# A change to a kernel

A Trainium2 kernel in raw Bass. Each change is traced through the code before it is run; then its result is given, and at the end why.

## The reference

~~~python
import numpy as np
import jax
import jax.numpy as jnp
def _softmax(x, axis=-1):
    return jax.nn.softmax(x, axis=axis)
def _gelu(x):
    return jax.nn.gelu(x, approximate=True)
def _silu(x):
    return jax.nn.silu(x)
def _sigmoid(x):
    return jax.nn.sigmoid(x)
def _layernorm(x, axis=-1, eps=1e-05):
    m = jnp.mean(x, axis=axis, keepdims=True)
    v = jnp.var(x, axis=axis, keepdims=True)
    return (x - m) / jnp.sqrt(v + eps)
def _scatter_add(tgt, idx, src, axis=0):
    return tgt.at[idx].add(src)
def _segment_sum(src, seg, n):
    return jax.ops.segment_sum(src, seg, n)
kernel_name = 'mk_macaron_d1_jaxref_r8_1eaaf5'
def setup_inputs(seed: int=0):
    np.random.seed(seed)
    _w = jnp.asarray
    def _L0_attn_setup():
        import jax, jax.numpy as jnp
        import numpy as np
        key = jax.random.key(seed)
        ks = jax.random.split(key, 5)
        Bsz, T, d = (8, 256, 128)
        x = jax.random.normal(ks[0], (Bsz, T, d), dtype=jnp.float32)
        W_in = jax.random.normal(ks[1], (d, d), dtype=jnp.float32) * (1.0 / np.sqrt(d))
        b_in = jnp.zeros((d,), dtype=jnp.float32)
        log_A = -jnp.ones((d,), dtype=jnp.float32)
        B_vec = jax.random.normal(ks[2], (d,), dtype=jnp.float32) * 0.05
        C = jax.random.normal(ks[3], (d, d), dtype=jnp.float32) * 0.05
        D = jnp.zeros((d,), dtype=jnp.float32)
        return {'x': x, 'W_in': W_in, 'b_in': b_in, 'log_A': log_A, 'B_vec': B_vec, 'C': C, 'D': D}
    _L0_attn_in = _L0_attn_setup()
    def _L0_ffn_setup():
        import jax, jax.numpy as jnp
        import numpy as np
        NUM_EXPERTS = 8
        EXPERT_CAPACITY = 2.0
        key = jax.random.key(seed)
        k1, k2, k3, k4 = jax.random.split(key, 4)
        B, T, C, H, E = (4, 512, 128, 512, NUM_EXPERTS)
        x = jax.random.normal(k1, (B, T, C), jnp.float32)
        gate_w = jax.random.normal(k2, (C, E), jnp.float32) * 0.02
        w1 = jax.random.normal(k3, (E, C, H), jnp.float32) * 0.02
        w2 = jax.random.normal(k4, (E, H, C), jnp.float32) * 0.02
        return {'x': x, 'gate_w': gate_w, 'w1': w1, 'w2': w2}
    _L0_ffn_in = _L0_ffn_setup()
    _d = {'L0_attn_x': _L0_attn_in['x'], 'L0_attn_W_in': _L0_attn_in['W_in'], 'L0_attn_b_in': _L0_attn_in['b_in'], 'L0_attn_log_A': _L0_attn_in['log_A'], 'L0_attn_B_vec': _L0_attn_in['B_vec'], 'L0_attn_C': _L0_attn_in['C'], 'L0_attn_D': _L0_attn_in['D'], 'L0_ffn_gate_w': _L0_ffn_in['gate_w'], 'L0_ffn_w1': _L0_ffn_in['w1'], 'L0_ffn_w2': _L0_ffn_in['w2']}
    _x0 = _d['L0_attn_x']
    _d['L0_attn_x'] = jax.random.normal(jax.random.fold_in(jax.random.key(seed), 1), (16, 256, 128), dtype=_x0.dtype)
    del _x0
    return _d
def reference(L0_attn_x, L0_attn_W_in, L0_attn_b_in, L0_attn_log_A, L0_attn_B_vec, L0_attn_C, L0_attn_D, L0_ffn_gate_w, L0_ffn_w1, L0_ffn_w2):
    def _L0_attn_ref(x, W_in, b_in, log_A, B_vec, C, D):
        import jax, jax.numpy as jnp
        import numpy as np
        u = jnp.einsum('btd,de->bte', x, W_in) + b_in
        A = -jnp.exp(log_A)
        b = u * B_vec
        a = jnp.broadcast_to(A, b.shape)
        def combine(e1, e2):
            a1, b1 = e1
            a2, b2 = e2
            return (a1 * a2, b1 * a2 + b2)
        _, h_seq = jax.lax.associative_scan(combine, (a, b), axis=1)
        y = jnp.einsum('bts,sd->btd', h_seq, C)
        return y + x * D
    def _L0_ffn_ref(x, gate_w, w1, w2):
        import jax, jax.numpy as jnp
        import numpy as np
        NUM_EXPERTS = 8
        EXPERT_CAPACITY = 2.0
        B, T, C = x.shape
        E = gate_w.shape[1]
        cap = int(EXPERT_CAPACITY * T / E)
        scores = jnp.einsum('BTC,CE->BTE', x, gate_w)
        probs = jax.nn.softmax(scores, axis=-1)
        probs_et = jnp.transpose(probs, (0, 2, 1))
        top_p, top_idx = jax.lax.top_k(probs_et, cap)
        xin = jnp.take_along_axis(x[:, None, :, :], top_idx[..., None], axis=2)
        h = jax.nn.gelu(jnp.einsum('BElC,ECH->BElH', xin, w1), approximate=False)
        y = jnp.einsum('BElH,EHC->BElC', h, w2)
        y = y * top_p[..., None]
        b_idx = jnp.arange(B)[:, None, None]
        out = jnp.zeros((B, T, C), x.dtype).at[b_idx, top_idx].add(y)
        return out
    x = L0_attn_x
    x = x + 0.5 * _L0_ffn_ref(_layernorm(x, axis=-1), L0_ffn_gate_w, L0_ffn_w1, L0_ffn_w2)
    x = x + _L0_attn_ref(_layernorm(x, axis=-1), L0_attn_W_in, L0_attn_b_in, L0_attn_log_A, L0_attn_B_vec, L0_attn_C, L0_attn_D)
    x = x + 0.5 * _L0_ffn_ref(_layernorm(x, axis=-1), L0_ffn_gate_w, L0_ffn_w1, L0_ffn_w2)
    return x
_drawn_inputs = setup_inputs
def setup_inputs(seed=0):
    import zlib
    import numpy as np
    out = dict(_drawn_inputs(seed))
    spreads = {'L0_attn_b_in': (0.0, 2.0), 'L0_attn_log_A': (-1.0, 0.6), 'L0_attn_D': (0.0, 0.1)}
    factors = {'L0_ffn_gate_w': 5.288, 'L0_ffn_w1': 4.719, 'L0_ffn_w2': 4.641}
    for name, (base, spread) in spreads.items():
        noise = np.random.default_rng([zlib.crc32(name.encode()), seed]).standard_normal(out[name].shape)
        drawn = base * np.exp(spread * noise) if base else spread * noise
        out[name] = jnp.asarray(drawn.astype(out[name].dtype))
    for name, factor in factors.items():
        out[name] = (out[name] * factor).astype(out[name].dtype)
    return out
~~~

## The kernel

This version passes the check below. Parts that the changes do not touch are left out, as marked.

~~~python
import numpy as np
from contextlib import ExitStack, contextmanager
import concourse.bass as bass
from concourse import mybir
FP32 = mybir.dt.float32
FP16 = mybir.dt.float16
INT32 = mybir.dt.int32
UINT32 = mybir.dt.uint32
ALU = mybir.AluOpType
ACT = mybir.ActivationFunctionType
AX = mybir.AxisListType
RED = bass.bass_isa.ReduceOp
class Chain:
    def __init__(self, eng, sem):
        self.eng, self.sem = eng, sem
        self.base, self.local, self.offset = 0, 0, 0
    def signal(self, instruction):
        instruction.then_inc(self.sem, 1)
        self.local += 1
    def wait(self):
        self.eng.wait_ge(self.sem, self.offset + self.base + self.local)
    def link(self, instruction):
        self.signal(instruction)
        self.wait()
    @contextmanager
    def loop(self, start, end, links):
        self.base, self.local = self.base + self.local, 0
        with self.eng.Fori(start, end) as i:
            self.offset = i * links
            self.base -= start * links
            yield i
            assert self.local == links, (self.local, links)
            self.base += start * links
        self.base, self.local, self.offset = self.base + (end - start) * links, 0, 0
def macaron_kernel(nc, x_d, w_in_d, b_in_d, log_a_d, b_vec_d, c_d, d_d, gate_d, w1_d, w2_d, out_d):
    B, T, C = x_d.shape
    E, _, H = w1_d.shape
    P = 128
    TH = T // P
    CAP = 2 * T // E
    HB = B // 2
    NPH = 4
    NCH = 4
    CB = HB // NCH
    CT = CB * TH
    HT = HB * TH
    PAIRS = E // 2
    HC = H // P
    UNITS = 2 * PAIRS * 2
    SLOTS = HB * CAP
    ROUNDS = CAP // 8
    assert C == P and SLOTS == 512 and 2 * CAP == P and HC == 4 and NCH == PAIRS
    EPS = 1e-5
    LN_SCALE = 2.0 ** 10
    GATE_TOP = 2.0 ** 13
    W_TOP = 2.0 ** 15
    H_SCALE = 2.0 ** -4
    Y_SCALE = 2.0 ** -15
    H_CREDIT = 4
    O_CREDIT = 4
    EXP_BITS = 0x7F800000
# ... lines 62 to 64 left out
    with ctx:
        def sb(name, shape, dt=FP32):
            return ctx.enter_context(nc.sbuf_tensor(name, shape, dt))
        def sem(name):
            return ctx.enter_context(nc.semaphore(name))
        x = sb("x", [P, B * TH, C])
        w1f = sb("w1f", [P, E, H])
        w2f = sb("w2f", [P, E, HC, C])
# ... lines 73 to 85 left out
        decay = sb("decay", [P, T])
        ident = sb("ident", [P, P])
        ident16 = sb("ident16", [P, P], FP16)
        iota = sb("iota", [P, T], FP16)
        half_neg = sb("half_neg", [P, HT])
        amax = sb("amax", [P, 4])
        amax_all = sb("amax_all", [P, 4])
        pow2 = sb("pow2", [P, 4])
        scale = sb("scale", [P, 4])
        gelu_scale = sb("gelu_scale", [P, 1])
        h_scale = sb("h_scale", [P, 1])
        exp_scale = sb("exp_scale", [P, 1])
        out_scale = sb("out_scale", [P, 1])
        stats = sb("stats", [P, NCH, CT, 6])
        mv = sb("mv", [P, NCH, CT, 2])
        var_eps = sb("var_eps", [P, NCH, CT])
        rstd = sb("rstd", [P, NCH, CT])
        stats_a = sb("stats_a", [P, HT, 6])
        mv_a = sb("mv_a", [P, HT, 2])
        var_eps_a = sb("var_eps_a", [P, HT])
        rstd_a = sb("rstd_a", [P, HT])
        carrier = sb("carrier", [P, 1])
        act_spare = sb("act_spare", [P, 1])
        zf = sb("zf", [P, CT, C])
        xn = sb("xn", [P, 2, HT, C], FP16)
        xt = sb("xt", [P, 2, CT, 2, P], FP16)
        za = sb("za", [P, CT, C])
        zd = sb("zd", [P, CT, C])
        zt = sb("zt", [P, CT * P])
        bt = sb("bt", [P, CT * P])
        hseq = sb("hseq", [P, CT * P])
        smax = sb("smax", [P, HT])
        sdiff = sb("sdiff", [P, HT, E])
        sexp = sb("sexp", [P, HT, E])
        ssum = sb("ssum", [P, HT])
        srec = sb("srec", [P, HT])
        xo = sb("xo", [P, O_CREDIT, TH, C])
        probs = sb("probs", [P, HT, E])
        RW = HB * E
        ranked = sb("ranked", [RW, T])
        top = sb("top", [RW, CAP])
        idx = sb("idx", [RW, CAP], UINT32)
        top2 = sb("top2", [RW, 2, CAP])
        idx2 = sb("idx2", [RW, 2, CAP])
        idx_s = sb("idx_s", [P, PAIRS, HB])
        top_s = sb("top_s", [P, PAIRS, HB])
        onehot = sb("onehot", [P, HB, PAIRS, T], FP16)
        onehot_t = sb("onehot_t", [P, 2, TH, PAIRS * P], FP16)
        xin = sb("xin", [P, 2, E, HB, CAP], FP16)
        hs = sb("hs", [P, 4, 2, 2 * SLOTS], FP16)
        yt = sb("yt", [P, HB, 2, CAP])
        yf = sb("yf", [P, 2, 4, C])
        ys = sb("ys", [P, 2, HB, PAIRS, C], FP16)
        ps = ctx.enter_context(nc.psum_tensor("ps", [P, 8, 512], FP32))
        Y_BANK, TY_BANK, SIDE_BANK, SCORE_BANK = 4, 5, 6, 7
        FINAL_BANKS = [0, 1, 2, 3, SIDE_BANK, SCORE_BANK, 0, 1]
        side = ps[:, SIDE_BANK, :]
        xt_banks = [ps[:, bank, :].bitcast(FP16).rearrange("p (t s c) -> p t s c", t=CT, s=2) for bank in (TY_BANK, Y_BANK)]
        gram = ps[:, 0, 0:C]
        score = ps[:, SCORE_BANK, 0:HT * E].rearrange("p (h b e) -> p h b e", h=TH, e=E)
        x_in = [sem(f"x_in{k}") for k in range(NCH + 1)]
        gate_in, w1_in, w2_in, att_in = sem("gate_in"), sem("w1_in"), sem("w2_in"), sem("att_in")
        consts = sem("consts")
        gate_max, gate_shared, gate_scaled = sem("gate_max"), sem("gate_shared"), sem("gate_scaled")
        w1_squares, w2_gram, w2_squares = sem("w1_squares"), sem("w2_gram"), sem("w2_squares")
        w_shared, w_scaled = sem("w_shared"), sem("w_scaled")
        w_high, w1_split, w2_split = sem("w_high"), sem("w1_split"), sem("w2_split")
        gate_high, gate_split = sem("gate_high"), sem("gate_split")
        loga_exp = sem("loga_exp")
        dve_chain, act_chain, pool_chain = sem("dve_chain"), sem("act_chain"), sem("pool_chain")
        ln_var, ln_rstd, xn_high = sem("ln_var"), sem("ln_rstd"), sem("xn_high")
        xn_ready, xn_last = sem("xn_ready"), sem("xn_last")
        xt_ready, xt_copied, scored = sem("xt_ready"), sem("xt_copied"), sem("scored")
        sdiff_ready, sexp_ready, probs_ready = sem("sdiff_ready"), sem("sexp_ready"), sem("probs_ready")
        pt_turned, topk_ready, topk_turned = sem("pt_turned"), sem("topk_ready"), sem("topk_turned")
        onehot_ready, turned, turned_copied = sem("onehot_ready"), sem("turned"), sem("turned_copied")
        gathered, high_copied, low_copied = sem("gathered"), sem("high_copied"), sem("low_copied")
# ... lines 163 to 171 left out
        CREDIT = 2
        def tiles_of(half, i):
            return bass.ds(half * HT + i * CT, CT) if not isinstance(i, int) else slice(half * HT + i * CT, half * HT + (i + 1) * CT)
        def at(i, n):
            return bass.ds(i, n) if not isinstance(i, int) else slice(i, i + n)
        def att_part(part):
            return slice(0, CT) if part == 0 else slice(CT, HT)
        block = ctx.enter_context(nc.Block())
        @block.sync
        def _(sp):
# ... lines 182 to 191 left out
            sp.dma_start(c_mat[:, :], c_d).then_inc(att_in, 16)
            sp.dma_start(d_row[:, :], d_d.rearrange("(a c) -> a c", a=1).broadcast_to([P, C])).then_inc(att_in, 16)
            for dst, src in ((b_in, b_in_d), (b_vec, b_vec_d), (log_a, log_a_d)):
                sp.dma_start(dst[:, :], src.rearrange("(c a) -> c a", a=1)).then_inc(att_in, 16)
            for k in range(2):
                sp.wait_ge(x_updated, O_CREDIT + 2 * HB + (k + 1) * HB // 2)
# ... lines 198 to 204 left out
        def _(pool):
            chain = Chain(pool, pool_chain)
            chain.link(nc.gpsimd.memset(ident[:, :], 0.0))
            chain.link(nc.gpsimd.affine_select(out=ident[:, :], in_=ident[:, :], compare_op=ALU.not_equal,
                                               fill=1.0, base=0, pattern=[[-1, P]], channel_multiplier=1))
            nc.gpsimd.tensor_copy(ident16[:, :], ident[:, :]).then_inc(consts, 1)
            nc.gpsimd.memset(half_neg[:, :], -0.5).then_inc(consts, 1)
            nc.gpsimd.iota(iota[:, :], pattern=[[1, T]], base=0, channel_multiplier=0,
                           allow_small_or_imprecise_dtypes=True).then_inc(consts, 1)
            pool.wait_ge(consts, 3)
            def ffn_rstd(c, k=0):
                pool.wait_ge(ln_var, c + 1)
                nc.gpsimd.tensor_tensor(rstd[:, k, :], var_eps[:, k, :], half_neg[:, 0:CT], ALU.pow).then_inc(ln_rstd, 1)
            def att_rstd_pool(p, part):
                pool.wait_ge(att_var, (p - 1) * 2 + part + 1)
                t = att_part(part)
                nc.gpsimd.tensor_tensor(rstd_a[:, t], var_eps_a[:, t], half_neg[:, t], ALU.pow).then_inc(att_rstd, 1)
            def att_skip(a, half, i):
                pool.wait_ge(z_ready, a + 1)
                if not (isinstance(a, int) and a == 0):
                    pool.wait_ge(xd_added, a)
                tiles = tiles_of(half, i)
                chain.link(nc.gpsimd.tensor_tensor(zd[:, :, :], za[:, :, :],
                                                   d_row[:, :].unsqueeze(1).broadcast_to([P, CT, C]), ALU.mult))
                nc.gpsimd.tensor_tensor(x[:, tiles, :], x[:, tiles, :], zd[:, :, :], ALU.add).then_inc(xd_added, 1)
            def xn_part(c, i, z=zf):
                pool.wait_ge(xn_high, c + 1)
                hi, lo = (xn[:, part, at(i * CT, CT), :] for part in range(2))
                nc.gpsimd.tensor_tensor(lo, z[:, :, :], hi, ALU.subtract).then_inc(xn_ready, 1)
            def y_low(p, i):
                for g in range(2):
                    pool.wait_ge(y_high, (p * PAIRS + i) * 2 + g + 1)
                    hi, lo = (ys[:, part, 4 * g:4 * g + 4, at(i, 1), :] for part in range(2))
                    nc.gpsimd.tensor_tensor(lo, yf[:, g, :, :].unsqueeze(2), hi, ALU.subtract).then_inc(y_split, 1)
            def x_update(p, b, k):
                pool.wait_ge(o_copied, O_CREDIT + p * HB + b + 1)
                xs = x[:, at((p % 2) * HT + b * TH, TH), :]
                nc.gpsimd.tensor_tensor(xs, xs, xo[:, k, :, :], ALU.add).then_inc(x_updated, 1)
            pool.nop().then_inc(y_split, CREDIT)
            pool.nop().then_inc(x_updated, O_CREDIT)
            pool.wait_ge(gate_max, 1)
            nc.gpsimd.partition_all_reduce(amax_all[:, 2:3], amax[:, 2:3], P, RED.max).then_inc(gate_shared, 1)
            for i in range(NCH):
                ffn_rstd(i, i)
# ... lines 249 to 251 left out
            for k, squares in enumerate((w1_squares, w2_squares)):
                pool.wait_ge(squares, 1)
                nc.gpsimd.partition_all_reduce(amax_all[:, k:k + 1], amax[:, k:k + 1], P, RED.add).then_inc(w_shared, 1)
            pool.wait_ge(w_high, 1)
            nc.gpsimd.tensor_tensor(w1s[:, 1, :, :], w1f[:, :, :], w1s[:, 0, :, :], ALU.subtract).then_inc(w1_split, 1)
            pool.wait_ge(w_high, 2)
            nc.gpsimd.tensor_tensor(w2s[:, 1, :, :, :], w2f[:, :, :, :], w2s[:, 0, :, :, :], ALU.subtract).then_inc(w2_split, 1)
            for p in range(NPH):
                half, nxt = p - 1, (p + 1) * NCH
# ... lines 261 to 280 left out
        def _(act):
            chain = Chain(act, act_chain)
            def tables(function):
                nc.scalar.activation(act_spare[:, :], half_neg[:, 0:1], function)
            def xt_copy(c, k=0):
                act.wait_ge(xt_ready, c + 1)
                nc.scalar.copy(xt[:, k, :, :, :], xt_banks[k]).then_inc(xt_copied, 1)
            def zt_copy(a):
                act.wait_ge(zt_ready, a + 1)
                nc.scalar.copy(zt[:, :], side).then_inc(zt_copied, 1)
            def bt_make(a):
                act.wait_ge(u_ready, a + 1)
                if not (isinstance(a, int) and a == 0):
                    act.wait_ge(hseq_ready, a)
                nc.scalar.activation(bt[:, :], side, ACT.Identity, bias=b_times_b[:, :],
                                     scale=b_vec[:, :]).then_inc(bt_ready, 1)
            def softmax_exp(ph):
                act.wait_ge(sdiff_ready, ph + 1)
                nc.scalar.activation(sexp[:, :, :], sdiff[:, :, :], ACT.Exp, scale=exp_scale[:, :]).then_inc(sexp_ready, 1)
            def turned_copy(p, b, k):
                act.wait_ge(turned, p * HB + b + 1)
                if not (p == 0 and isinstance(b, int) and b < 2):
                    act.wait_ge(gathered, p * HB + b - 1)
                nc.scalar.copy(onehot_t[:, k, :, :].rearrange("p h s -> p (h s)"),
                               ps[:, Y_BANK + k, :].bitcast(FP16)).then_inc(turned_copied, 1)
            def high_copy(p, b, k):
                act.wait_ge(gathered, p * HB + b + 1)
                nc.scalar.copy(xin[:, 0, :, at(b, 1), :],
                               ps[:, 2 * k, :].rearrange("p (e o s) -> p e o s", e=E, o=1)).then_inc(high_copied, 1)
            def gelu(p, i, u):
                n = p * UNITS + i * 4 + u
                act.wait_ge(up_done, n + 1)
                act.wait_ge(h_low, n + 1)
                nc.scalar.activation(hf[:, u, :], ps[:, 2 * (u % 2):2 * (u % 2) + 2, :].rearrange("p a b -> p (a b)"),
                                     ACT.Gelu, scale=gelu_scale[:, :]).then_inc(gelu_done, 1)
            def high(p, i, u):
                n = p * UNITS + i * 4 + u
                if u in act_high[p]:
                    act.wait_ge(gelu_done, CREDIT + n + 1)
                    nc.scalar.activation(hs[:, u, 0, :], hf[:, u, :], ACT.Copy, scale=h_scale[:, :]).then_inc(h_high, 1)
            def y_high_copy(p, i):
                for g in range(2):
                    act.wait_ge(y_weighed, CREDIT + (p * PAIRS + i) * 2 + g + 1)
                    nc.scalar.copy(ys[:, 0, 4 * g:4 * g + 4, at(i, 1), :], yf[:, g, :, :].unsqueeze(2)).then_inc(y_high, 1)
            def y_copy(p, i, k):
                act.wait_ge(down_done, p * E + i * 2 + k + 1)
                nc.scalar.copy(yt[:, :, k, :], ps[:, Y_BANK, :].rearrange("p (b s) -> p b s", b=HB)).then_inc(y_copied, 1)
            def o_copy(p, b, k):
                act.wait_ge(scattered, p * HB + b + 1)
                act.wait_ge(x_updated, p * HB + b + 1)
                nc.scalar.activation(xo[:, k, :, :], ps[:, k, 0:TH * C].rearrange("p (h c) -> p h c", h=TH), ACT.Copy,
                                     scale=out_scale[:, :]).then_inc(o_copied, 1)
# ... lines 333 to 407 left out
        def _(dve):
            chain = Chain(dve, dve_chain)
            link = chain.link
            def carry():
                nc.vector.tensor_scalar(carrier[:, :], half_neg[:, 0:1], 1.0, None, ALU.mult)
            def statistics(tile, st):
                for t in range(st.shape[1]):
                    last = nc.vector.bn_stats(st[:, t, :], x[:, tile + t, :])
                link(last)
            def variance(st, m, ve, ready, scale=1.0):
                for t in range(st.shape[1]):
                    last = nc.vector.bn_aggr(m[:, t, :], st[:, t, :])
                link(last)
                nc.vector.tensor_scalar(ve, m[:, :, 1], EPS, scale, ALU.add, ALU.mult).then_inc(ready, 1)
            def normalise(half, i, m, r, z, first=0):
                for t in range(CT):
                    last = nc.vector.tensor_scalar(z[:, t, :], x[:, half * HT + i * CT + t, :], m[:, at(first + t, 1), 0],
                                                   r[:, at(first + t, 1)], ALU.subtract, ALU.mult)
                return last
            def ffn_stats(half, i, k=0):
                statistics(half * HT + i * CT, stats[:, k])
            def ffn_var(k=0):
                variance(stats[:, k], mv[:, k], var_eps[:, k, :], ln_var, LN_SCALE ** -2)
            def ffn_norm(c, half, i, k=0, z=zf, p=0):
                dve.wait_ge(ln_rstd, c + 1)
                if not isinstance(c, int):
                    dve.wait_ge(xn_ready, NCH + p * (NCH - 1) + i)
                elif c >= NCH:
                    dve.wait_ge(xn_ready, NCH + (p + 1) * (NCH - 1))
                elif c >= 2:
                    dve.wait_ge(xn_ready, c - 1)
                link(normalise(half, i, mv[:, k], rstd[:, k, :], z))
                nc.vector.tensor_copy(xn[:, 0, at(i * CT, CT), :], z[:, :, :]).then_inc(xn_high, 1)
            def xn_low(p, i):
                dve.wait_ge(xn_high, (p + 2) * NCH)
                hi, lo = (xn[:, part, i * CT:(i + 1) * CT, :] for part in range(2))
                nc.vector.tensor_tensor(lo, zf[:, :, :], hi, ALU.subtract).then_inc(xn_last, 1)
                dve.wait_ge(xn_last, p + 1)
            def att_stats(half, part):
                t = att_part(part)
                statistics(half * HT + t.start, stats_a[:, t])
                variance(stats_a[:, t], mv_a[:, t], var_eps_a[:, t], att_var)
            def att_norm(a, half, i):
                if isinstance(i, int):
                    dve.wait_ge(att_rstd, half * 2 + 1)
                else:
                    dve.wait_ge(att_rstd, half * 2 + 2)
                if not (isinstance(a, int) and a == 0):
                    dve.wait_ge(xd_added, a)
                    dve.wait_ge(zt_ready, a)
                normalise(half, i, mv_a, rstd_a, za, i * CT).then_inc(z_ready, 1)
            def scan_constants():
                dve.wait_ge(loga_exp, 1)
                link(nc.vector.memset(decay[:, :], -1.0))
                nc.vector.tensor_scalar(b_times_b[:, :], b_in[:, :], b_vec[:, :], None, ALU.mult)
                link(nc.vector.tensor_scalar(decay[:, :], decay[:, :], exp_a[:, :], None, ALU.mult))
            def att_scan(a):
                dve.wait_ge(bt_ready, a + 1)
                for b in range(CB):
                    rows = slice(b * T, (b + 1) * T)
                    last = nc.vector.tensor_tensor_scan(hseq[:, rows], decay[:, :], bt[:, rows], 0.0, ALU.mult, ALU.add)
                last.then_inc(hseq_ready, 1)
            def att_add(a, half, i):
                dve.wait_ge(v_ready, a + 1)
                dve.wait_ge(xd_added, a + 1)
                xs = x[:, tiles_of(half, i), :]
                nc.vector.tensor_tensor(xs, side.rearrange("p (t c) -> p t c", t=CT), xs, ALU.add).then_inc(v_added, 1)
            def softmax_diff(ph):
                dve.wait_ge(scored, (ph + 1) * NCH)
                sc = score.rearrange("p h b e -> p (h b) e")
                link(nc.vector.tensor_reduce(smax[:, :], sc, AX.X, ALU.max))
                nc.vector.tensor_tensor(sdiff[:, :, :], sc, smax[:, :].unsqueeze(2).broadcast_to([P, HT, E]),
                                        ALU.subtract).then_inc(sdiff_ready, 1)
            def softmax_probs(ph):
                dve.wait_ge(sexp_ready, ph + 1)
                link(nc.vector.tensor_reduce(ssum[:, :], sexp[:, :, :], AX.X, ALU.add))
                link(nc.vector.reciprocal(srec[:, :], ssum[:, :]))
                nc.vector.tensor_tensor(probs[:, :, :], sexp[:, :, :], srec[:, :].unsqueeze(2).broadcast_to([P, HT, E]),
                                        ALU.mult).then_inc(probs_ready, 1)
            def topk(ph, meanwhile={}):
                dve.wait_ge(pt_turned, ph + 1)
                link(nc.vector.tensor_copy(ranked[:, :], side[0:RW, 0:T]))
                def keep(r):
                    cols = slice(8 * r, 8 * r + 8)
                    nc.vector.tensor_copy(idx2[:, :, cols], idx[:, cols].unsqueeze(1).broadcast_to([RW, 2, 8]))
                    return nc.vector.tensor_scalar(top2[:, :, cols], top[:, cols].unsqueeze(1).broadcast_to([RW, 2, 8]),
                                                   Y_SCALE, None, ALU.mult)
                for r in range(ROUNDS):
                    best = top[:, 8 * r:8 * r + 8]
                    chain.signal(nc.vector.max(best, ranked[:, :]))
                    if r > 0:
                        keep(r - 1)
                    chain.wait()
                    found = nc.vector.max_index(idx[:, 8 * r:8 * r + 8], best, ranked[:, :])
                    if r in meanwhile:
                        meanwhile[r]()
                    if r < ROUNDS - 1:
                        found = nc.vector.match_replace(ranked[:, :], best, ranked[:, :], -1.0)
                    link(found)
                keep(ROUNDS - 1).then_inc(topk_ready, 1)
                dve.wait_ge(topk_turned, ph + 1)
                for dst, at0 in ((idx_s, 0), (top_s, RW)):
                    src = side[:, at0:at0 + RW].rearrange("p (b q o) -> p o q b", q=PAIRS, o=2)
                    for par in range(2):
                        rows = slice(par * CAP, (par + 1) * CAP)
                        last = nc.vector.tensor_copy(dst[rows, :, :], src[rows, par, :, :])
                link(last)
            def build(p, b):
                for q in range(PAIRS):
                    last = nc.vector.tensor_scalar(onehot[:, at(b, 1), q, :], iota[:, :].unsqueeze(1),
                                                   idx_s[:, q, at(b, 1)], None, ALU.is_equal)
                last.then_inc(onehot_ready, 1)
            def low_copy(p, b, k):
                dve.wait_ge(gathered, p * HB + b + 1)
                nc.vector.tensor_scalar(xin[:, 1, :, at(b, 1), :],
                                        ps[:, 2 * k + 1, :].rearrange("p (e o s) -> p e o s", e=E, o=1),
                                        1.0, None, ALU.mult).then_inc(low_copied, 1)
            def h_parts(p, i, u):
                n = p * UNITS + i * 4 + u
                if u not in act_high[p]:
                    dve.wait_ge(gelu_done, CREDIT + n + 1)
                    link(nc.vector.tensor_scalar(hs[:, u, 0, :], hf[:, u, :], h_scale[:, :], None, ALU.mult))
                else:
                    dve.wait_ge(h_high, highs[p] + i * len(act_high[p]) + act_high[p].index(u) + 1)
                nc.vector.scalar_tensor_tensor(hs[:, u, 1, :], hf[:, u, :], h_scale[:, :], hs[:, u, 0, :],
                                               ALU.mult, ALU.subtract).then_inc(h_low, 1)
            def y_weigh(p, i, g, bank=TY_BANK):
                n = (p * PAIRS + i) * 2 + g
                dve.wait_ge(y_turned, n + 1)
                dve.wait_ge(y_split, n + 1)
                nc.vector.tensor_tensor(yf[:, g, :, :], ps[:, bank, :].rearrange("p (b c) -> p b c", b=4),
                                        top_s[:, at(i, 1), 4 * g:4 * g + 4].rearrange("p o b -> p (o b)").unsqueeze(2).broadcast_to([P, 4, C]),
                                        ALU.mult).then_inc(y_weighed, 1)
            def y_low_final(p, g):
                dve.wait_ge(y_high, (p * PAIRS + PAIRS - 1) * 2 + g + 1)
                hi, lo = (ys[:, part, 4 * g:4 * g + 4, PAIRS - 1, :] for part in range(2))
                nc.vector.tensor_tensor(lo, yf[:, g, :, :], hi, ALU.subtract).then_inc(y_final, 1)
            def x_update_final(p, b):
                dve.wait_ge(scattered, p * HB + b + 1)
                xs = x[:, (p % 2) * HT + b * TH:(p % 2) * HT + (b + 1) * TH, :]
                nc.vector.scalar_tensor_tensor(xs, ps[:, FINAL_BANKS[b], 0:TH * C].rearrange("p (h c) -> p h c", h=TH),
                                               out_scale[:, :], xs, ALU.mult, ALU.add).then_inc(x_final, 1)
            dve.nop().then_inc(low_copied, CREDIT)
            dve.nop().then_inc(h_low, H_CREDIT)
            dve.nop().then_inc(y_weighed, CREDIT)
            def pow2_scale(cols):
                link(nc.vector.tensor_scalar(pow2[:, cols].bitcast(INT32), amax_all[:, cols].bitcast(INT32),
                                             EXP_BITS, None, ALU.bitwise_and))
                link(nc.vector.tensor_scalar(pow2[:, cols], pow2[:, cols], 2.0 ** -60, None, ALU.max))
                link(nc.vector.reciprocal(scale[:, cols], pow2[:, cols]))
                link(nc.vector.tensor_scalar(scale[:, cols], scale[:, cols], GATE_TOP, None, ALU.mult))
            dve.wait_ge(gate_in, 16)
            nc.vector.tensor_reduce(amax[:, 2:3], gwf[:, :], AX.X, ALU.max, apply_absolute_value=True).then_inc(gate_max, 1)
            dve.wait_ge(gate_shared, 1)
            pow2_scale(slice(2, 3))
            nc.vector.tensor_scalar(exp_scale[:, :], pow2[:, 2:3], 1.0 / (GATE_TOP * LN_SCALE), None, ALU.mult).then_inc(gate_scaled, 1)
            def weight_scale(k):
                dve.wait_ge(w_shared, k + 1)
                w, pw, sc = amax_all[:, k:k + 1], pow2[:, k:k + 1], scale[:, k:k + 1]
                link(nc.vector.tensor_scalar(w, w, 2.0 ** -100, 2.0 ** 100, ALU.max, ALU.min))
                link(nc.vector.tensor_scalar(pw.bitcast(INT32), w.bitcast(INT32), 1, EXP_BITS,
                                             ALU.logical_shift_right, ALU.bitwise_and))
                link(nc.vector.tensor_scalar(pw, pw, 2.0 ** 64, None, ALU.mult))
                link(nc.vector.reciprocal(sc, pw))
                link(nc.vector.tensor_scalar(sc, sc, W_TOP, None, ALU.mult))
                if k == 0:
                    nc.vector.tensor_scalar(h_scale[:, :], sc, H_SCALE, None, ALU.mult)
                    nc.vector.tensor_scalar(gelu_scale[:, :], pw, 1.0 / (W_TOP * LN_SCALE), None, ALU.mult).then_inc(w_scaled, 1)
                else:
                    link(nc.vector.tensor_scalar(out_scale[:, :], pow2[:, 0:1], pw, None, ALU.mult))
                    nc.vector.tensor_scalar(out_scale[:, :], out_scale[:, :], 0.5 / (W_TOP * W_TOP * H_SCALE * Y_SCALE),
                                            None, ALU.mult).then_inc(w_scaled, 1)
            def w2_square_sum():
                dve.wait_ge(w2_gram, 1)
                link(nc.vector.tensor_tensor(hseq[:, 0:C], gram, ident[:, :], ALU.mult))
                nc.vector.tensor_reduce(amax[:, 1:2], hseq[:, 0:C], AX.X, ALU.add).then_inc(w2_squares, 1)
            def first_norm(i):
                ffn_norm(i, 0, i, i, za if i % 2 else zf)
            for i in range(NCH):
                dve.wait_ge(x_in[i], 16)
                ffn_stats(0, i, i)
                ffn_var(i)
                if i == 1:
                    dve.wait_ge(gate_high, 1)
                    nc.vector.scalar_tensor_tensor(gws[:, 1, :], gwf[:, :], scale[:, 2:3], gws[:, 0, :],
                                                   ALU.mult, ALU.subtract).then_inc(gate_split, 1)
                if i >= 1:
                    first_norm(i - 1)
# ... lines 596 to 601 left out
            for p in range(NPH):
# ... lines 603 to 636 left out
                h_parts(p, 0, 2)
                with chain.loop(0, PAIRS - 1, (4 - len(act_high[p])) + 3 * with_ffn) as i:
                    if with_att:
                        att_norm(att + i + 1, half, i + 1)
# ... lines 641 to 664 left out
                if with_ffn:
                    softmax_probs(p + 1)
                    topk(p + 1, {0: lambda: y_weigh(p, PAIRS - 1, 0), 1: lambda: y_weigh(p, PAIRS - 1, 1, Y_BANK)})
                else:
                    y_weigh(p, PAIRS - 1, 0)
                    y_weigh(p, PAIRS - 1, 1, Y_BANK)
# ... lines 671 to 674 left out
                if with_ffn:
                    dve.wait_ge(x_updated, O_CREDIT + (p + 1) * HB)
        @block.tensor
        def _(pe):
            def att_turn(a):
                pe.wait_ge(z_ready, a + 1)
                for t in range(CT):
                    last = nc.tensor.transpose(side[:, t * P:(t + 1) * P], za[:, t, :], ident[:, :])
                last.then_inc(zt_ready, 1)
            def att_in_proj(a):
                pe.wait_ge(zt_copied, a + 1)
                nc.tensor.matmul(side, w_in[:, :], zt[:, :], start=True, stop=True).then_inc(u_ready, 1)
            def att_out_proj(a):
                pe.wait_ge(hseq_ready, a + 1)
                for t in range(CT):
                    last = nc.tensor.matmul(side[:, t * P:(t + 1) * P], hseq[:, t * P:(t + 1) * P], c_mat[:, :],
                                            start=True, stop=True)
                last.then_inc(v_ready, 1)
            def xn_turn(c, i, k=0, p=0):
                if isinstance(i, int) and c >= NCH:
                    pe.wait_ge(xn_last, c // NCH)
                elif isinstance(i, int):
                    pe.wait_ge(xn_ready, c + 1)
                else:
                    pe.wait_ge(xn_ready, NCH + p * (NCH - 1) + i + 1)
                if not (isinstance(c, int) and c < NCH):
                    pe.wait_ge(y_weighed, CREDIT + 2 * (c - NCH))
                for t in range(CT):
                    for part in range(2):
                        last = nc.tensor.transpose(xt_banks[k][:, t, part, :], xn[:, part, i * CT + t, :], ident16[:, :])
                last.then_inc(xt_ready, 1)
            def scores(c, i, buf=0):
                pe.wait_ge(xt_copied, c + 1)
                for t in range(CT):
                    dst = score[:, t % TH, i * CB + t // TH, :]
                    for k, (a, b) in enumerate(((0, 0), (0, 1), (1, 0))):
                        last = nc.tensor.matmul(dst, xt[:, buf, t, a, :], gws[:, b, :], start=(k == 0), stop=(k == 2))
                last.then_inc(scored, 1)
            def turn_probs(ph):
                pe.wait_ge(probs_ready, ph + 1)
                for h in range(TH):
                    last = nc.tensor.transpose(side[0:RW, h * P:(h + 1) * P],
                                               probs[:, h * HB:(h + 1) * HB, :].rearrange("p b e -> p (b e)"), ident[:, :])
                last.then_inc(pt_turned, 1)
            def turn_topk(ph):
                pe.wait_ge(topk_ready, ph + 1)
                for k, m in enumerate((idx2, top2)):
                    last = nc.tensor.transpose(side[:, k * RW:(k + 1) * RW], m[:, :, :].rearrange("r a s -> r (a s)"),
                                               ident[0:RW, 0:RW])
                last.then_inc(topk_turned, 1)
            def turn_onehot(p, b, k):
                pe.wait_ge(onehot_ready, p * HB + b + 1)
                dst = ps[:, Y_BANK + k, :].bitcast(FP16).rearrange("p (h q s) -> p h q s", h=TH, q=PAIRS)
                for h in range(TH):
                    for q in range(PAIRS):
                        last = nc.tensor.transpose(dst[:, h, q, :], onehot[:, b, q, h * P:(h + 1) * P], ident16[:, :])
                last.then_inc(turned, 1)
            def gather(p, b, k):
                pe.wait_ge(turned_copied, p * HB + b + 1)
                pe.wait_ge(high_copied, p * HB + b + 1)
                pe.wait_ge(low_copied, p * HB + b + 1)
                for part in range(2):
                    for h in range(TH):
                        last = nc.tensor.matmul(ps[:, 2 * k + part, :], xn[:, part, b * TH + h, :], onehot_t[:, k, h, :],
                                                start=(h == 0), stop=(h == TH - 1))
                last.then_inc(gathered, 1)
            def up(p, i, u):
                n = p * UNITS + i * 4 + u
                pe.wait_ge(gelu_done, n + 1)
                e = i * 2 + u // 2
                for j in range(2):
                    cols = slice((2 * (u % 2) + j) * P, (2 * (u % 2) + j + 1) * P)
                    for k, (a, b) in enumerate(((0, 0), (0, 1), (1, 0))):
                        last = nc.tensor.matmul(ps[:, 2 * (u % 2) + j, :], w1s[:, a, e, cols],
                                                xin[:, b, e, :, :].rearrange("p b s -> p (b s)"),
                                                start=(k == 0), stop=(k == 2))
                last.then_inc(up_done, 1)
            def down(p, i, u):
                n = p * UNITS + i * 4 + u
                e = i * 2 + u // 2
                pe.wait_ge(h_low, H_CREDIT + n + 1)
                if u % 2 == 0:
                    pe.wait_ge(y_copied, p * E + e + 1)
                for j in range(2):
                    for k, (a, b) in enumerate(((0, 0), (1, 0), (0, 1))):
                        last = nc.tensor.matmul(ps[:, Y_BANK, :], w2s[:, a, e, 2 * (u % 2) + j, :],
                                                hs[:, u, b, j * SLOTS:(j + 1) * SLOTS],
                                                start=(u % 2 == 0 and j == 0 and k == 0), stop=(u % 2 == 1 and j == 1 and k == 2))
                if u % 2 == 1:
                    last.then_inc(down_done, 1)
            def turn_y(p, i, g, bank=TY_BANK):
                n = (p * PAIRS + i) * 2 + g
                pe.wait_ge(y_copied, 1 + p * E + i * 2 + 2)
                if bank != Y_BANK:
                    pe.wait_ge(y_weighed, n + 1)
                for b in range(4):
                    last = nc.tensor.transpose(ps[:, bank, b * P:(b + 1) * P], yt[:, 4 * g + b, :, :].rearrange("p a s -> p (a s)"), ident[:, :])
                last.then_inc(y_turned, 1)
            def scatter(p, b, k, pairs):
                if 0 in pairs and p < NPH - 1:
                    pe.wait_ge(o_copied, p * HB + b + 1)
                for h in range(TH):
                    for q in pairs:
                        for part in range(2):
                            last = nc.tensor.matmul(ps[:, k, h * C:(h + 1) * C], onehot[:, b, q, h * P:(h + 1) * P],
                                                    ys[:, part, b, q, :], start=(h == 0 and q == 0 and part == 0),
                                                    stop=(h == TH - 1 and q == PAIRS - 1 and part == 1))
                if PAIRS - 1 in pairs:
                    last.then_inc(scattered, 1)
# ... lines 784 to 792 left out
            for e in range(E):
                if e == 1:
                    turn_probs(0)
                for k in range(HC):
                    last = nc.tensor.matmul(gram, w2f[:, e, k, :], w2f[:, e, k, :], start=(e == 0 and k == 0),
                                            stop=(e == E - 1 and k == HC - 1))
            last.then_inc(w2_gram, 1)
# ... lines 800 to 887 left out
_INS = ['L0_attn_x', 'L0_attn_W_in', 'L0_attn_b_in', 'L0_attn_log_A', 'L0_attn_B_vec', 'L0_attn_C', 'L0_attn_D',
        'L0_ffn_gate_w', 'L0_ffn_w1', 'L0_ffn_w2']
def kernel(**inputs):
# ... lines 891 to 896 left out
    for name in _INS:
        a = _np.ascontiguousarray(inputs[name])
        arrays[f"in_{name}_dram"] = a
        args.append(nc.dram_tensor(f"in_{name}_dram", a.shape, _mybir.dt.from_np(a.dtype), kind="ExternalInput").ap())
    shape = inputs['L0_attn_x'].shape
    out = nc.dram_tensor("out_dram", shape, _mybir.dt.float32, kind="ExternalOutput").ap()
# ... lines 903 to 906 left out
~~~

## The check

Each version is built for the chip and then run in the instruction-level simulator with its race detector on. The run must end, and the outputs must be finite and agree with the reference within bounds. A version can fail by a data race, a semaphore race, a deadlock, NaN or inf, wrong values, a read of memory that it has not written, or a refusal by the build. The simulator fills memory that was never written with NaN and refuses most reads of bytes that still belong to an earlier tile. The race detector takes semaphore waits and drains, with what follows from them, as order. Queue order serves between TensorE's matmuls and transposes, except in the row-tile case below; on another engine it does not order a compute instruction's write after an earlier compute instruction's read, whatever the distance. It also counts as data races, when nothing orders them, two engines on one PSUM bank and 32-partition quadrant, reads included; two matmuls from different row tiles of one tiling mode into one bank and quadrant; and two Pool instructions in which different Q7 cores both read or both write the same 16 partitions, the cores being counted from each operand's start partition. A wait on an engine's compute instruction covers its earlier compute instructions. Most reads of SBUF or PSUM bytes last written under another tensor's name are refused, padding included.

## Change 1, to the kernel above

~~~diff
--- before.py
+++ after.py
@@ -14,14 +14,14 @@
     def __init__(self, eng, sem):
         self.eng, self.sem = eng, sem
         self.base, self.local, self.offset = 0, 0, 0
-    def signal(self, instruction):
+    def counted(self, instruction):
         instruction.then_inc(self.sem, 1)
         self.local += 1
-    def wait(self):
+    def hold(self):
         self.eng.wait_ge(self.sem, self.offset + self.base + self.local)
     def link(self, instruction):
-        self.signal(instruction)
-        self.wait()
+        self.counted(instruction)
+        self.hold()
     @contextmanager
     def loop(self, start, end, links):
         self.base, self.local = self.base + self.local, 0
@@ -122,11 +122,15 @@
         xo = sb("xo", [P, O_CREDIT, TH, C])
         probs = sb("probs", [P, HT, E])
         RW = HB * E
-        ranked = sb("ranked", [RW, T])
-        top = sb("top", [RW, CAP])
-        idx = sb("idx", [RW, CAP], UINT32)
-        top2 = sb("top2", [RW, 2, CAP])
-        idx2 = sb("idx2", [RW, 2, CAP])
+        ranked = sb("ranked", [TH * RW, P])
+        top = sb("top", [TH * RW, CAP])
+        idx = sb("idx", [TH * RW, CAP], UINT32)
+        top2 = sb("top2", [TH * RW, 2, CAP])
+        idx2 = sb("idx2", [TH * RW, 2, CAP])
+        top_s2 = sb("top_s2", [P, PAIRS, HB])
+        second = sb("second", [P, 2, RW])
+        first_wins = sb("first_wins", [P, RW])
+        idx_diff = sb("idx_diff", [P, RW])
         idx_s = sb("idx_s", [P, PAIRS, HB])
         top_s = sb("top_s", [P, PAIRS, HB])
         onehot = sb("onehot", [P, HB, PAIRS, T], FP16)
@@ -486,32 +490,50 @@
                                         ALU.mult).then_inc(probs_ready, 1)
             def topk(ph, meanwhile={}):
                 dve.wait_ge(pt_turned, ph + 1)
-                link(nc.vector.tensor_copy(ranked[:, :], side[0:RW, 0:T]))
-                def keep(r):
-                    cols = slice(8 * r, 8 * r + 8)
-                    nc.vector.tensor_copy(idx2[:, :, cols], idx[:, cols].unsqueeze(1).broadcast_to([RW, 2, 8]))
-                    return nc.vector.tensor_scalar(top2[:, :, cols], top[:, cols].unsqueeze(1).broadcast_to([RW, 2, 8]),
-                                                   Y_SCALE, None, ALU.mult)
+                link(nc.vector.tensor_copy(ranked[:, :], side[:, 0:P]))
+                def keep(r, h):
+                    rows, cols = slice(h * RW, (h + 1) * RW), slice(8 * r, 8 * r + 8)
+                    places = cols if h == 0 else slice(CAP - 8 * r - 8, CAP - 8 * r)
+                    back = slice(None, None, 1 - 2 * h)
+                    nc.vector.tensor_scalar(idx2[rows, :, places][:, :, back], idx[rows, cols].unsqueeze(1).broadcast_to([RW, 2, 8]),
+                                            float(h * P), None, ALU.add)
+                    return nc.vector.tensor_scalar(top2[rows, :, places][:, :, back],
+                                                   top[rows, cols].unsqueeze(1).broadcast_to([RW, 2, 8]), 1.0, None, ALU.mult)
                 for r in range(ROUNDS):
                     best = top[:, 8 * r:8 * r + 8]
-                    chain.signal(nc.vector.max(best, ranked[:, :]))
+                    chain.counted(nc.vector.max(best, ranked[:, :]))
                     if r > 0:
-                        keep(r - 1)
-                    chain.wait()
+                        keep(r - 1, 0)
+                    chain.hold()
                     found = nc.vector.max_index(idx[:, 8 * r:8 * r + 8], best, ranked[:, :])
                     if r in meanwhile:
                         meanwhile[r]()
                     if r < ROUNDS - 1:
                         found = nc.vector.match_replace(ranked[:, :], best, ranked[:, :], -1.0)
-                    link(found)
-                keep(ROUNDS - 1).then_inc(topk_ready, 1)
+                    chain.counted(found)
+                    if r > 0:
+                        keep(r - 1, 1)
+                    chain.hold()
+                keep(ROUNDS - 1, 0)
+                keep(ROUNDS - 1, 1).then_inc(topk_ready, 1)
                 dve.wait_ge(topk_turned, ph + 1)
-                for dst, at0 in ((idx_s, 0), (top_s, RW)):
-                    src = side[:, at0:at0 + RW].rearrange("p (b q o) -> p o q b", q=PAIRS, o=2)
-                    for par in range(2):
-                        rows = slice(par * CAP, (par + 1) * CAP)
-                        last = nc.vector.tensor_copy(dst[rows, :, :], src[rows, par, :, :])
+                idx_a, top_a = side[:, 0:RW], side[:, 2 * RW:3 * RW]
+                link(nc.vector.tensor_copy(second[:, :, :], side.rearrange("p (k h r) -> p k h r", k=4, h=2)[:, 0:2, 1, :]))
+                idx_b, top_b = second[:, 0, :], second[:, 1, :]
+                nc.vector.tensor_tensor(first_wins[:, :], top_a, top_b, ALU.is_ge)
+                link(nc.vector.tensor_tensor(idx_diff[:, :], idx_a, idx_b, ALU.subtract))
+                chain.counted(nc.vector.tensor_tensor(idx_diff[:, :], idx_diff[:, :], first_wins[:, :], ALU.mult))
+                def of_parity(m, par):
+                    rows = slice(par * CAP, (par + 1) * CAP)
+                    return m[rows, :].rearrange("p (b q o) -> p o q b", q=PAIRS, o=2)[:, par, :, :]
+                for par in range(2):
+                    nc.vector.tensor_tensor(top_s2[par * CAP:(par + 1) * CAP, :, :], of_parity(top_a, par), of_parity(top_b, par), ALU.max)
+                chain.hold()
+                for par in range(2):
+                    last = nc.vector.tensor_tensor(idx_s[par * CAP:(par + 1) * CAP, :, :], of_parity(idx_b, par),
+                                                   of_parity(idx_diff, par), ALU.add)
                 link(last)
+                nc.vector.tensor_scalar(top_s[:, :, :], top_s2[:, :, :], Y_SCALE, None, ALU.mult)
             def build(p, b):
                 for q in range(PAIRS):
                     last = nc.vector.tensor_scalar(onehot[:, at(b, 1), q, :], iota[:, :].unsqueeze(1),
@@ -712,15 +734,11 @@
                 last.then_inc(scored, 1)
             def turn_probs(ph):
                 pe.wait_ge(probs_ready, ph + 1)
-                for h in range(TH):
-                    last = nc.tensor.transpose(side[0:RW, h * P:(h + 1) * P],
-                                               probs[:, h * HB:(h + 1) * HB, :].rearrange("p b e -> p (b e)"), ident[:, :])
-                last.then_inc(pt_turned, 1)
+                nc.tensor.transpose(side[:, 0:P], probs[:, :, :].rearrange("p t e -> p (t e)"), ident[:, :]).then_inc(pt_turned, 1)
             def turn_topk(ph):
                 pe.wait_ge(topk_ready, ph + 1)
                 for k, m in enumerate((idx2, top2)):
-                    last = nc.tensor.transpose(side[:, k * RW:(k + 1) * RW], m[:, :, :].rearrange("r a s -> r (a s)"),
-                                               ident[0:RW, 0:RW])
+                    last = nc.tensor.transpose(side[:, k * P:(k + 1) * P], m[:, :, :].rearrange("r a s -> r (a s)"), ident[:, :])
                 last.then_inc(topk_turned, 1)
             def turn_onehot(p, b, k):
                 pe.wait_ge(onehot_ready, p * HB + b + 1)
~~~

### Trace

1. Hunks in order.
- `Chain`: `signal` becomes `counted`, `wait` becomes `hold`, and `link` calls both.
- Buffers: `ranked` goes from [64, 256] to [128, 128]. `top`, `idx`, `top2`, `idx2` go to 128 rows. New are `top_s2` [128, 4, 8], `second` [128, 2, 64], `first_wins` and `idx_diff` [128, 64].
- `topk`: `ranked` is filled from `side[:, 0:P]`, `keep` takes a half h, the second half is stored reversed, and a merge builds `idx_s` and `top_s`.
- `turn_probs`: one transpose into `side[:, 0:P]`.
- `turn_topk`: two full 128×128 transposes into `side` columns 0:128 and 128:256.

2. Constants: B=16, T=256, E=8, so TH=2, CAP=64, HB=8, HT=16, PAIRS=4, RW=64, ROUNDS=8. TH*RW=128 rows, within the partition limit.

3. The rename. Printed users of the old names are only `topk` and `link`, and all of them are changed. Pool and Vector bodies use `chain.link` and `chain.loop`, which keep their names. Some engine bodies are left out, so a use there cannot be checked. `counted` raises `local` by one per increment and `hold` waits for offset+base+local, as before.

4. Space. The larger row counts cost no bytes per partition. `ranked` shrinks from 1024 to 512 bytes; the new buffers add 128+512+256+256=1152. Net growth is 640 bytes. The printed tensors sum to about 163,900 bytes. The left-out `w1s`, `w2s` and small weights would bring about 34,400 more; a separate `hf` would bring 16,384. Without it the sum is near 198,300, some 14 KiB under the usable 208 KiB. With it, about 214,700 bytes exceed that figure although the earlier version builds, so the total is not known exactly.

5. `turn_probs`. `score` is laid out (h b e), so tile t = h*8+b and `probs` flattened (t e) has column h*64+b*8+e, 128 columns. The transpose gives row h*64+b*8+e and column = token within half h. Every partition of `side[:, 0:128]` is written before `pt_turned`, and the copy into `ranked` reads exactly that. Does the wider write collide in quadrants 2 and 3 of bank 6? `turn_probs` waits `probs_ready`, a Vector instruction behind that engine's earlier `side` reads, and a wait on it covers earlier ones. Scalar's reads of `side` precede `hseq_ready` through `bt_ready`, so they are behind it too.

6. Loop, r=0: `max` writes `top[:, 0:8]`, `hold`, `max_index` writes `idx[:, 0:8]`, `match_replace` rewrites `ranked`, is counted, then `hold`. The hold covers `max_index` as well.
r=1: `max` writes `top[:, 8:16]`; `keep(0, 0)` reads `top` and `idx` columns 0:8 of rows 0:64, all covered by the last hold. After `match_replace` is counted, `keep(0, 1)` reads rows 64:128 of columns 0:8. Concurrently written are `idx[:, 8:16]` and `ranked`, different bytes.
r=4: `keep(3, 0)` and `keep(3, 1)` read columns 24:32, covered by round 3's hold.
r=7: `found` is the `max_index`, counted; `keep(6, 1)`; hold. Then `keep(7, 0)` and `keep(7, 1)` read columns 56:64, covered. `topk_ready` sits on the final instruction, and a wait there covers every earlier `keep`.
The pair `max_index` then `match_replace` reads and rewrites `ranked` with no wait between. Its instruction order is unaltered by the diff; only its row count and width change, and the address relation is the same full tensor.

7. Reversal. For h=1, r=0 the places are 56:64; r=3 gives 32:40; r=7 gives 0:8. With step −1, element 8r+j lands at 63−8r−j. All of `idx2` and `top2`, both copies, rows 0:128, are written before the transposes. Is a negative step legal? The Trainium skill's Vector page lists step +1 or −1 among access patterns its faster modes accept, so the engine can run it. Whether the builder's slicing takes `slice(None, None, -1)` is not settled by the lines; a reversed eight-element slice of an already sliced view is an ordinary start, step and count.

8. `idx` is UINT32 read by `tensor_scalar` with an fp32 add of 0.0 or 128.0, output fp32. Vector converts integers, exact below 2^24, so indices 0..255 are exact. Row starts 0 and 64 match between input and output.

9. `turn_topk`. Input [128, 128] with the full identity gives `side[a*64+s, h*64+b*8+e]`. Columns 0:64 are first-half indices, 64:128 second-half, 128:192 and 192:256 the same for values. `idx_a` and `top_a` take 0:64 and 128:192. `side` split (k=4, h=2, r=64), with `[:, 0:2, 1, :]`, reads 64:128 and 192:256. No unwritten column is read. Each transpose overwrites its own columns; clearing the bank's bits harms nothing, since nothing is accumulating there at that time.

10. Merge algorithm. A is descending and B is descending stored reversed, so slot s compares A[s] with B[63−s]. The maxima over s are exactly the 64 largest of the union. Does `first_wins` agree with the `max`? `is_ge` picks A on equality, where the values are equal, so the index and the value belong to one token or to an exact tie. `idx_b + (idx_a − idx_b)*flag` is exact in fp32. Slot order changes, but gather, weighting and scatter use the same slot numbering, so the sum is unaffected.

11. Operand legality. The Trainium skill's PSUM page says a Vector instruction given two PSUM tensor inputs reads the second as zeros. `first_wins` takes `top_a` (PSUM) with `top_b` (`second`, SBUF). `idx_diff` takes `idx_a` with `idx_b`, one of each. `top_s2` likewise. `idx_s` takes two SBUF inputs, both starting at par*64. The copy into `second` is precisely what avoids two PSUM inputs.

12. Merge ordering. `second` is linked before use. `first_wins` and the subtraction are independent; the link on the subtraction covers both. The multiply is counted, two `top_s2` writes follow, and `hold` covers the multiply. `idx_s` reads `idx_diff` and `idx_b`, both covered. `link(last)` covers the earlier `top_s2` writes, so the `top_s` multiply reads finished data. `of_parity` maps b*8+q*2+o to [o=par, q, b], rows par*64 onward, and both parities fill all 128 rows of `idx_s` and `top_s2`.

13. The `top_s` write has no link after it, whereas the removed copies did. Does `y_weigh` read it early? The next `y_weigh` for that phase waits `y_turned`, which follows `y_copied`, `down_done`, `up`, `gathered`, `turned_copied`, `turned` and `onehot_ready`. That last is raised by `build`, issued on Vector after `top_s`, and a wait on it covers the earlier write. The `meanwhile` weighings of phase p, at r=0 and r=1, read the old `top_s` before later chain holds, so the overwrite is ordered after them. `build` reads `idx_s` right after the link that covers it.

14. Bank 6 afterwards. The last `side` reads are the `top_s2` maxima, before `link(last)`. Any later tensor write gated on `onehot_ready`, `z_ready` or `probs_ready` issued after `topk` is behind them, as were the removed copies. The left-out order of the phase loop is not needed for that comparison. Reuse of `second`, `idx_diff`, `first_wins` and `top_s2` one phase later comes behind many holds. Increments of `pt_turned`, `topk_ready` and `topk_turned` stay one per call, so no wait total shifts.

15. Weighing: no fault was found in indices, tie rule, PSUM operand count or waits. The riskiest access is the unlinked `top_s` write, closed by `onehot_ready` in `turn_onehot` and the chain to `y_turned`. What remains open is the builder's acceptance of the reversed slice, the exact space total and unseen users of the renamed methods. The forecast is a pass.

Verdict before the run: it passes the check (chance of passing: 83 in 100).

### Result

The version passed the check.

## Why change 1 passed

A near version gave wrong values:

~~~text
output 0 (16, 256, 128): relative error 9.533e-02 (under 2e-2 is asked for); farthest at (1, 99, 82): 1.3007614612579346 for 3.2156076431274414
~~~

From that version to this one (the hunks that bear on the fault; 3 others are left out):

~~~diff
--- before.py
+++ after.py
@@ -487,16 +491,19 @@
             def topk(ph, meanwhile={}):
                 dve.wait_ge(pt_turned, ph + 1)
-                link(nc.vector.tensor_copy(ranked[:, :], side[0:RW, 0:T]))
-                def keep(r):
-                    cols = slice(8 * r, 8 * r + 8)
-                    nc.vector.tensor_copy(idx2[:, :, cols], idx[:, cols].unsqueeze(1).broadcast_to([RW, 2, 8]))
-                    return nc.vector.tensor_scalar(top2[:, :, cols][:, :, ::-1], top[:, cols].unsqueeze(1).broadcast_to([RW, 2, 8]),
-                                                   Y_SCALE, None, ALU.mult)
+                link(nc.vector.tensor_copy(ranked[:, :], side[:, 0:P]))
+                def keep(r, h):
+                    rows, cols = slice(h * RW, (h + 1) * RW), slice(8 * r, 8 * r + 8)
+                    places = cols if h == 0 else slice(CAP - 8 * r - 8, CAP - 8 * r)
+                    back = slice(None, None, 1 - 2 * h)
+                    nc.vector.tensor_scalar(idx2[rows, :, places][:, :, back], idx[rows, cols].unsqueeze(1).broadcast_to([RW, 2, 8]),
+                                            float(h * P), None, ALU.add)
+                    return nc.vector.tensor_scalar(top2[rows, :, places][:, :, back],
+                                                   top[rows, cols].unsqueeze(1).broadcast_to([RW, 2, 8]), 1.0, None, ALU.mult)
                 for r in range(ROUNDS):
                     best = top[:, 8 * r:8 * r + 8]
-                    chain.signal(nc.vector.max(best, ranked[:, :]))
+                    chain.counted(nc.vector.max(best, ranked[:, :]))
                     if r > 0:
-                        keep(r - 1)
-                    chain.wait()
+                        keep(r - 1, 0)
+                    chain.hold()
                     found = nc.vector.max_index(idx[:, 8 * r:8 * r + 8], best, ranked[:, :])
                     if r in meanwhile:
@@ -504,13 +511,28 @@
                     if r < ROUNDS - 1:
                         found = nc.vector.match_replace(ranked[:, :], best, ranked[:, :], -1.0)
-                    link(found)
-                keep(ROUNDS - 1).then_inc(topk_ready, 1)
+                    chain.counted(found)
+                    if r > 0:
+                        keep(r - 1, 1)
+                    chain.hold()
+                keep(ROUNDS - 1, 0)
+                keep(ROUNDS - 1, 1).then_inc(topk_ready, 1)
                 dve.wait_ge(topk_turned, ph + 1)
-                for dst, at0 in ((idx_s, 0), (top_s, RW)):
-                    src = side[:, at0:at0 + RW].rearrange("p (b q o) -> p o q b", q=PAIRS, o=2)
-                    for par in range(2):
-                        rows = slice(par * CAP, (par + 1) * CAP)
-                        last = nc.vector.tensor_copy(dst[rows, :, :], src[rows, par, :, :])
+                idx_a, top_a = side[:, 0:RW], side[:, 2 * RW:3 * RW]
+                link(nc.vector.tensor_copy(second[:, :, :], side.rearrange("p (k h r) -> p k h r", k=4, h=2)[:, 0:2, 1, :]))
+                idx_b, top_b = second[:, 0, :], second[:, 1, :]
+                nc.vector.tensor_tensor(first_wins[:, :], top_a, top_b, ALU.is_ge)
+                link(nc.vector.tensor_tensor(idx_diff[:, :], idx_a, idx_b, ALU.subtract))
+                chain.counted(nc.vector.tensor_tensor(idx_diff[:, :], idx_diff[:, :], first_wins[:, :], ALU.mult))
+                def of_parity(m, par):
+                    rows = slice(par * CAP, (par + 1) * CAP)
+                    return m[rows, :].rearrange("p (b q o) -> p o q b", q=PAIRS, o=2)[:, par, :, :]
+                for par in range(2):
+                    nc.vector.tensor_tensor(top_s2[par * CAP:(par + 1) * CAP, :, :], of_parity(top_a, par), of_parity(top_b, par), ALU.max)
+                chain.hold()
+                for par in range(2):
+                    last = nc.vector.tensor_tensor(idx_s[par * CAP:(par + 1) * CAP, :, :], of_parity(idx_b, par),
+                                                   of_parity(idx_diff, par), ALU.add)
                 link(last)
+                nc.vector.tensor_scalar(top_s[:, :, :], top_s2[:, :, :], Y_SCALE, None, ALU.mult)
             def build(p, b):
                 for q in range(PAIRS):
~~~

The rule comes from the code: slot s of `top2` and slot s of `idx2` must describe one token, because `build` makes the slot's one-hot row from `idx_s` and `y_weigh` multiplies that slot's row by `top_s`.

The reversal is where this could break. In `keep`, both writes use the same `places` and the same `back`, so for h=1 the value and the index of rank 8r+j both land at slot 63−8r−j. The merge keeps them together: `first_wins` picks the index by `ALU.is_ge`, and the value is the `ALU.max` of the same two slots. An ascending second half against a descending first half makes the 64 maxima the top 64 of the union.

The near version keeps the unsplit top-k of the first kernel, and its printed lines differ from that passing kernel only in one reversal. Its `keep` writes `top2[:, :, cols][:, :, ::-1]` but `idx2[:, :, cols]` unreversed. Within each group of eight, the token of rank 8r+j gets the weight of rank 8r+7−j. The right tokens are gathered and scattered back with neighbours' probabilities, which gives finite wrong values. That fits the message: relative error 9.533e-02, 1.30 for 3.22 at (1, 99, 82). The message names no line; that single difference from the passing first kernel pins it.

The trace in hindsight. The forecast was right. Steps 7 and 10 decided it: both tensors reversed to slot 63−8r−j, then "the index and the value belong to one token". Recounted: r=3 gives places 32:40, r=7 gives 0:8, and net growth is 640 bytes.



Step 4 leans on left-out buffers, step 3 on unseen users of the old names, and steps 13 and 14 on the unprinted order of `build` and the phase loop. Step 6 closes `max_index` before `match_replace` by the unaltered order. The pass settles the space total, the renamed methods and the reversed slice for the build, and the orderings for the simulator; a chip was not run.

To carry over. When a top-k is split and one part is stored reversed, check that values and indices get the same places and the same step in every write, and that the merge selects both by the same comparison.
